# A change to a kernel

A Trainium2 kernel in Tile for eight cores. Each change is traced through the code before it is run; then its result is given, and at the end why.

## The inputs

From the reference program:

~~~python
kernel_name = 'mk_audio_tower_d1_tok_audfeat512_r4_8caf32'
~~~

The reference program's inputs, by name, type and shape, before any split over the cores:

~~~text
x: bfloat16 [16, 375, 64]
L0_tok_kernel: bfloat16 [9, 64, 128]
L0_tok_bias: bfloat16 [128]
L0_attn_Wq: bfloat16 [128, 128]
L0_attn_bq: bfloat16 [128]
L0_attn_Wk: bfloat16 [128, 128]
L0_attn_bk: bfloat16 [128]
L0_attn_Wo: bfloat16 [128, 128]
L0_attn_bo: bfloat16 [128]
L0_attn_gamma: bfloat16 [128]
L0_attn_beta: bfloat16 [128]
L0_ffn_Wq: bfloat16 [512, 128]
L0_ffn_bq: bfloat16 [512]
L0_ffn_ln_g: bfloat16 [64]
L0_ffn_ln_b: bfloat16 [64]
L0_ffn_keys0: bfloat16 [64, 32]
L0_ffn_keys1: bfloat16 [64, 32]
L0_ffn_expert_down: bfloat16 [4096, 128]
L0_ffn_expert_up: bfloat16 [4096, 128]
~~~

## The kernel

This version passes the check below. Lines that stand in the diff are not repeated here, as marked.

~~~python
import math
import concourse.bass as bass
from concourse import mybir
F32 = mybir.dt.float32
BF = mybir.dt.bfloat16
FH = mybir.dt.float16
I32 = mybir.dt.int32
OP = mybir.AluOpType
AF = mybir.ActivationFunctionType
AX = mybir.AxisListType
NB = 2
TILES = [(0, 128), (128, 128), (256, 112)]
L = 367
LP = 368
WIN = [(0, 218), (0, 346), (128, 239)]
WIN24 = [(0, 140), (116, 152), (244, 123)]
HALF_W = (90, 84, 12)
NEG = -1.0e9
CR = 384.0
IDX = 2.0 ** -22
def input_shard_spec():
    return {"x": (("core_a", "core_b", "hbm"), None, None)}
def kernel(tc, ins, outs):
    nc = tc.nc
    out = outs[0]
    V, S, G, T = nc.vector, nc.scalar, nc.gpsimd, nc.tensor
    PS = bass.MemoryType.PSUM
# ... lines 28 to 34 stand in the diff
        psv = es.enter_context(tc.tile_pool(name="psv", bufs=2, space=PS))
        def bank(shape, dt=F32):
            return psa.tile(shape, dt, name="bka", tag="bka")
        def bankq(shape, dt=F32):
# ... lines 39 to 44 stand in the diff
        xs = []
        for b in range(NB):
            t = cst.tile([128, 3, 128], BF, name=f"xs{b}")
            base = x[b, 0:1, :]
            def win(r0, rows, base=base):
                return bass.AP(base.tensor, base.offset + 64 * r0, [(64, rows), (1, 128)])
            nc.sync.dma_start(out=t[:, 0, :], in_=win(0, 128))
            nc.scalar.dma_start(out=t[:, 1, :], in_=win(128, 128))
            nc.sync.dma_start(out=t[0:118, 2, :], in_=win(256, 118))
            xs.append(t)
        kern = ins["L0_tok_kernel"]
        Wc = cst.tile([128, 4, 128], BF, name="Wc")
        Wc8 = cst.tile([128, 128], BF, name="Wc8")
        kfl = kern[:, :, :].rearrange("k c f -> (k c) f")
        nc.scalar.dma_start(out=Wc[:], in_=kfl[0:512, :].rearrange("(a p) f -> p a f", p=128))
        nc.scalar.dma_start(out=Wc8[64:128, :], in_=kfl[512:576, :])
        def bcast_load(name, n, eng):
            t = cst.tile([128, n], BF, name="bc_" + name)
            eng.dma_start(out=t[:], in_=ins[name][:].partition_broadcast(128))
            return t
        def col_load(name, eng):
            t = cst.tile([128, 1], BF, name="col_" + name)
            eng.dma_start(out=t[:], in_=ins[name][:].rearrange("(p o) -> p o", o=1))
            return t
        def row_load(name, n, eng):
            t = cst.tile([1, n], BF, name="row_" + name)
            eng.dma_start(out=t[:], in_=ins[name][:].rearrange("(o n) -> o n", o=1))
            return t
        tokb = bcast_load("L0_tok_bias", 128, nc.sync)
        aWq = cst.tile([128, 128], BF, name="aWq")
        aWk = cst.tile([128, 128], BF, name="aWk")
        aWo = cst.tile([128, 128], BF, name="aWo")
        nc.sync.dma_start(out=aWq[:], in_=ins["L0_attn_Wq"][:, :])
        nc.sync.dma_start(out=aWk[:], in_=ins["L0_attn_Wk"][:, :])
        nc.sync.dma_start(out=aWo[:], in_=ins["L0_attn_Wo"][:, :])
        abq = col_load("L0_attn_bq", nc.sync)
        abo = row_load("L0_attn_bo", 128, nc.sync)
        gam = bcast_load("L0_attn_gamma", 128, nc.sync)
        bet = bcast_load("L0_attn_beta", 128, nc.sync)
        fWq = cst.tile([128, 4, 128], BF, name="fWq")
        nc.sync.dma_start(out=fWq[:], in_=ins["L0_ffn_Wq"][:, :].rearrange("(c p) d -> p c d", p=128))
        fbq = cst.tile([128, 4], BF, name="fbq")
        gb = cst.tile([128, 2], BF, name="gb")
        with nc.allow_non_contiguous_dma(reason="small vectors"):
            nc.sync.dma_start(out=fbq[:], in_=ins["L0_ffn_bq"][:].rearrange("(c p) -> p c", p=128))
            for h2 in range(2):
                nc.sync.dma_start(out=gb[64 * h2:64 * h2 + 64, 0:1], in_=ins["L0_ffn_ln_g"][:].rearrange("(p o) -> p o", o=1))
                nc.sync.dma_start(out=gb[64 * h2:64 * h2 + 64, 1:2], in_=ins["L0_ffn_ln_b"][:].rearrange("(p o) -> p o", o=1))
        keys = cst.tile([64, 2, 32], BF, name="keys")
        nc.sync.dma_start(out=keys[:, 0, :], in_=ins["L0_ffn_keys0"][:, :])
        nc.sync.dma_start(out=keys[:, 1, :], in_=ins["L0_ffn_keys1"][:, :])
        edn = cst.tile([128, 128], BF, name="edn")
        eup = cst.tile([128, 128], BF, name="eup")
        nc.sync.dma_start(out=edn[:], in_=ins["L0_ffn_expert_down"][0:128, :])
        nc.sync.dma_start(out=eup[:], in_=ins["L0_ffn_expert_up"][0:128, :])
        ones_f = cst.tile([128, 512], F32, name="ones_f")
        V.memset(ones_f[:], 1.0)
        ones = cst.tile([128, 512], BF, name="ones")
        V.memset(ones[:], 1.0)
        ident = cst.tile([128, 128], BF, name="ident")
        G.affine_select(ident[:], ones[:, 0:128], [[-1, 128]], OP.is_equal, 0.0, base=0, channel_multiplier=1)
        identh = cst.tile([128, 128], FH, name="identh")
        G.tensor_copy(identh[:], ident[:])
        xT = []
        xq = []
        for b in range(NB):
            t = cst.tile([128, 384], BF, name=f"xT{b}")
            q = cst.tile([128, 384], BF, name=f"xq{b}")
            G.memset(t[:, 374:384], 0.0)
            G.memset(q[:, 374:384], 0.0)
            xT.append(t)
            xq.append(q)
        mhalf = cst.tile([128, 4], F32, name="mhalf")
        V.memset(mhalf[:, 0:1], -0.5)
        V.memset(mhalf[:, 1:2], 0.5)
        V.memset(mhalf[:, 2:3], 1e-5)
        V.memset(mhalf[:, 3:4], 20.0 * math.log(2.0))
        mh8 = cst.tile([128, 8], F32, name="mh8")
        V.memset(mh8[:], -0.5)
        ph8 = cst.tile([128, 8], F32, name="ph8")
        V.memset(ph8[:], 0.5)
        def rstd_nmr(mv, n, k, name):
            ve = wk.tile([128, k], F32, name="ve" + name)
            r = wk.tile([128, k], F32, name="rs" + name)
            G.tensor_scalar(ve[0:n, :], mv[0:n, :, 1], 1e-5, 1.0, OP.add, OP.mult)
# ... lines 130 to 135 stand in the diff
                T.transpose(tp[:, r0:r0 + n], xs[b][0:n, j, :], ident[0:n, 0:n])
            V.tensor_copy(xT[b][:, 0:374], tp[:])
            S.activation(xq[b][:, 0:374], tp[:], AF.Square)
            wsp = bank([128, 4])
            for j, (t0, n) in enumerate(TILES):
                for k in range(4):
                    T.matmul(wsp[0:n, j:j + 1], xq[b][:, t0 + 2 * k:t0 + 2 * k + n], ones[:, 0:1], start=(k == 0), stop=False)
                T.matmul(wsp[0:n, j:j + 1], xq[b][64:128, t0 + 7:t0 + 7 + n], ones[64:128, 0:1], start=False, stop=True)
            cv = bank([128, 3, 128])
            for j, (t0, n) in enumerate(TILES):
                for k in range(4):
                    T.matmul(cv[0:n, j, :], xT[b][:, t0 + 2 * k:t0 + 2 * k + n], Wc[:, k, :], start=(k == 0), stop=False)
                T.matmul(cv[0:n, j, :], xT[b][64:128, t0 + 7:t0 + 7 + n], Wc8[64:128, :], start=False, stop=True)
            ws = wk.tile([128, 3], F32, name="ws")
            V.memset(ws[:], 1.0)
            V.tensor_scalar(ws[:, 0:2], wsp[:, 0:2], 0.0, None, OP.max)
            V.tensor_scalar(ws[0:112, 2:3], wsp[0:112, 2:3], 0.0, None, OP.max)
            wn = wk.tile([128, 3], F32, name="wn")
            G.tensor_tensor(wn[:], ws[:], ph8[:, 0:3], OP.pow)
            sc = wk.tile([128, 3], F32, name="sc")
            V.tensor_scalar(sc[:], wn[:], 1e-7, 1.0, OP.add, OP.max)
            rc = wk.tile([128, 3], F32, name="rc")
            V.reciprocal(rc[:], sc[:])
            V.tensor_scalar(sc[:], rc[:], 1.0 / (1.0 + 1e-7), None, OP.mult)
            th = wk.tile([128, 3, 128], F32, name="th")
            h = cst.tile([128, 3, 128], F32, name=f"h{b}")
            z = cst.tile([128, 3, 128], FH, name=f"z{b}")
            st = wk.tile([128, 3, 6], F32, name="st")
# ... lines 164 to 170 stand in the diff
                V.bn_aggr(mv[0:n, j, :], st[0:n, j, :])
            r = rstd_nmr(mv, 128, 3, "1")
            tz = bank([128, LP], FH)
            zT = cst.tile([128, LP], FH, name=f"zT{b}")
            for j, (t0, n) in enumerate(TILES):
                V.tensor_scalar(z[0:n, j, :], h[0:n, j, :], mv[0:n, j, 0:1], r[0:n, j:j + 1], OP.subtract, OP.mult)
                T.transpose(tz[:, t0:t0 + n], z[0:n, j, :], identh[0:n, 0:n])
            V.tensor_copy(zT[:], tz[:])
            hb = cst.tile([128, 3, 128], F32, name=f"hb{b}")
            for j, (t0, n) in enumerate(TILES):
                G.tensor_tensor(hb[0:n, j, :], h[0:n, j, :], bet[0:n, :], OP.add)
            hs.append(hb)
            zs.append(z)
            zTs.append(zT)
        tokenizer(0)
        wqt = bank([128, 2, 128], BF)
        T.transpose(wqt[:, 0, :], aWq[:], ident[:])
        T.transpose(wqt[:, 1, :], aWk[:], ident[:])
        wT = cst.tile([128, 2, 128], BF, name="wT")
        V.tensor_copy(wT[:], wqt[:])
        ap_ = bank([128, 132])
        T.matmul(ap_[:, 0:128], wT[:, 0, :], wT[:, 1, :], start=True, stop=True)
        T.matmul(ap_[:, 128:129], wT[:, 1, :], abq[:], start=True, stop=True)
        Am = cst.tile([128, 128], FH, name="Am")
        cvec = cst.tile([128, 1], F32, name="cvec")
        isq = 1.0 / math.sqrt(128.0)
        V.tensor_scalar(Am[:], ap_[:, 0:128], isq, None, OP.mult)
        V.tensor_scalar(cvec[:], ap_[:, 128:129], isq, None, OP.mult)
        masters = []
        zero = cst.tile([128, 346], BF, name="zero")
        G.memset(zero[:], 0.0)
        for i, hw in enumerate(HALF_W):
            m = cst.tile([128, 346], BF, name=f"mast{i}")
            G.affine_select(m[:], zero[:], [[1, 346]], OP.is_ge, NEG, base=-128 + hw, channel_multiplier=-1)
# ... lines 205 to 216 stand in the diff
        G.affine_select(Cm[:], o64[:], [[-64, 2], [0, 64]], OP.is_ge, 0.0, base=0, channel_multiplier=1)
        G.affine_select(Cm[:], Cm[:], [[64, 2], [0, 64]], OP.is_ge, 0.0, base=63, channel_multiplier=-1)
        Cmf = Cm[:].rearrange("p a b -> p (a b)")
        V.tensor_tensor(Cmf, Cmf, ident[:], OP.add)
        wqp = bank([128, 512])
        for c in range(4):
            T.matmul(wqp[:, 128 * c:128 * c + 128], fWq[:, c, :], Cmf, start=True, stop=True)
        WqcT = cst.tile([128, 512], FH, name="WqcT")
        V.tensor_copy(WqcT[:], wqp[:])
        bqp = bank([1, 512])
        for c in range(4):
            T.matmul(bqp[:, 128 * c:128 * c + 128], fbq[:, c:c + 1], Cmf, start=True, stop=True)
        bqr = cst.tile([1, 512], FH, name="bqr")
        V.tensor_copy(bqr[:], bqp[:])
        Mh = cst.tile([128, 4, 16], BF, name="Mh")
        G.affine_select(Mh[:], ones[:, 0:64].rearrange("p (c r) -> p c r", c=4), [[128, 4], [-32, 16]], OP.is_ge, 0.0, base=0, channel_multiplier=1)
        G.affine_select(Mh[:], Mh[:], [[-128, 4], [32, 16]], OP.is_ge, 0.0, base=31, channel_multiplier=-1)
# ... lines 234 to 253 stand in the diff
        V.tensor_reduce(kn[:], kf[:], AX.X, OP.add)
        V.tensor_scalar(kn[:], kn[:], 1e-24, None, OP.max)
        kr = cst.tile([64, 2], F32, name="kr")
        G.tensor_tensor(kr[:], kn[:], mh8[0:64, 0:2], OP.pow)
        k4 = cst.tile([64, 2, 2, 32], F32, name="k4")
        for h2 in range(2):
            V.tensor_tensor(k4[:, h2], keys[:], kr[:].unsqueeze(2).to_broadcast([64, 2, 32]), OP.mult)
        identf = cst.tile([128, 128], F32, name="identf")
        V.tensor_copy(identf[:], ident[:])
        kTp = bank([128, 64])
        T.transpose(kTp[:], k4[:].rearrange("p a b c -> p (a b c)"), identf[0:64, 0:64])
        KB = cst.tile([128, 4, 64], FH, name="KB")
        V.memset(KB[:], 0.0)
        kblk = cst.tile([64, 2, 64], FH, name="kblk")
        V.memset(kblk[:], 0.0)
        for gi in range(4):
            sl = slice(32 * gi, 32 * gi + 32)
            V.tensor_scalar(KB[sl, gi, :], kTp[sl, :], gbf[sl, 0:1], None, OP.mult)
# ... lines 272 to 292 stand in the diff
        ii = cst.tile([128, 64], I32, name="ii")
        G.iota(ii[:], [[1, 64]], base=0, channel_multiplier=0)
        irow = cst.tile([1, 8, 64], BF, name="irow")
        V.tensor_scalar(irow[:], ii[0:1, :].unsqueeze(1).to_broadcast([1, 8, 64]), 31.5, IDX, OP.subtract, OP.mult)
# ... lines 297 to 304 stand in the diff
        G.affine_select(SM[:, :, 7:135:8], ones[:, 0:128].rearrange("p (a b) -> p a b", a=8), [[-1, 8], [-8, 16]], OP.is_equal, 0.0, base=0, channel_multiplier=1)
        edp = bank([128, 128], BF)
        T.transpose(edp[:], edn[:], ident[:])
# ... lines 308 to 349 stand in the diff
                for w in range(3):
                    G.tensor_scalar(dg[0:n, w, 0:n], ident[0:n, 0:n], rz[0:n, w:w + 1], 1.0 / 3.0, OP.mult, OP.mult)
                pt = bank([128, 3, 128])
                pts = wk.tile([128, 3, 128], FH, name="pts")
                blks = []
                for kb in range(3):
                    lo, hi = max(c0, 128 * kb), min(c0 + cw, 128 * kb + 128)
                    if lo < hi:
                        assert lo == 128 * kb
                        blks.append((kb, lo - c0, hi - lo))
                for kb, lo, ks in blks:
                    for w in range(3):
                        src = E24[0:n, lo:lo + ks] if w == 2 else E2[0:n, w, lo:lo + ks]
                        T.matmul(pt[0:ks, kb, 0:n], src, dg[0:n, w, 0:n], start=(w == 0), stop=(w == 2))
                full = [kb for kb, lo, ks in blks if ks == 128]
                S.activation(pts[:, full[0]:full[-1] + 1, 0:n], pt[:, full[0]:full[-1] + 1, 0:n], AF.Copy)
                for kb, lo, ks in blks:
                    if ks < 128:
                        V.tensor_copy(pts[0:ks, kb, 0:n], pt[0:ks, kb, 0:n])
                rp = bank([128, 128])
                T.matmul(rp[0:n, :], ones[0:1, 0:n], abo[:], start=True, stop=False)
                T.matmul(rp[0:n, :], identh[0:n, 0:n], z[0:n, j, :], start=False, stop=False)
                for i, (kb, lo, ks) in enumerate(blks):
                    T.matmul(rp[0:n, :], pts[0:ks, kb, 0:n], zo[0:ks, kb, :], start=False, stop=(i == len(blks) - 1))
                st = wk.tile([128, 6], F32, name="st2")
                mv = wk.tile([128, 1, 2], F32, name="mv2")
                V.bn_stats(st[0:n, :], rp[0:n, :])
                V.bn_aggr(mv[0:n, 0, :], st[0:n, :])
                r = rstd_nmr(mv, n, 1, "2")
                y = wk.tile([128, 128], F32, name="y")
                V.tensor_scalar(y[0:n, :], rp[0:n, :], mv[0:n, 0, 0:1], r[0:n, 0:1], OP.subtract, OP.mult)
                y2 = wk.tile([128, 128], F32, name="y2")
                G.tensor_tensor(y2[0:n, :], y[0:n, :], gam[0:n, :], OP.mult)
                h1 = wk.tile([128, 128], F32, name="h1")
                G.tensor_tensor(h1[0:n, :], y2[0:n, :], hb[0:n, j, :], OP.add)
                h1b = cst.tile([128, 128], FH, name=f"h1b{b}{j}")
                S.activation(h1b[0:n, :], h1[0:n, :], AF.Copy)
                h1s[b, j] = h1b
                st3 = wk.tile([128, 6], F32, name="st3")
                mv3 = wk.tile([128, 1, 2], F32, name="mv3")
                V.bn_stats(st3[0:n, :], h1[0:n, :])
                V.bn_aggr(mv3[0:n, 0, :], st3[0:n, :])
                r3 = rstd_nmr(mv3, n, 1, "3")
                z2 = wk.tile([128, 128], FH, name="z2")
                V.tensor_scalar(z2[0:n, :], h1[0:n, :], mv3[0:n, 0, 0:1], r3[0:n, 0:1], OP.subtract, OP.mult)
                tz = bank([128, 128], FH)
                T.transpose(tz[:, 0:n], z2[0:n, :], identh[0:n, 0:n])
                S.activation(z2T[:, t0:t0 + n], tz[:, 0:n], AF.Copy)
        gTs = {}
# ... lines 399 to 441 stand in the diff
                T.matmul(d, ones[0:1, 0:n], Crow[:, 1, :], start=False, stop=False, skip_group_check=True)
                T.matmul(d, ones[0:1, 0:n], irowf, start=False, stop=True, skip_group_check=True)
            return vp
        def gelu(b):
# ... lines 446 to 452 stand in the diff
        def topk(b, j, vp):
            t0, n = TILES[j]
            vv = vp[:].rearrange("p (h s e) -> p h s e", h=8, s=2)
            tt = wk.tile([128, 8, 2, 16], F32, name="tt")
            sr = wk.tile([128, 16, 64], F32, name="sr")
            srv = sr[:].rearrange("p (h s) e -> p h s e", s=2)
            pairs = [(h, s) for h in range(8) for s in range(2)]
            for h, s in pairs:
                V.max(tt[0:n, h, s, 0:8], vv[0:n, h, s, :])
            for h, s in pairs:
                V.match_replace(srv[0:n, h, s, :], tt[0:n, h, s, 0:8], vv[0:n, h, s, :], -1e9)
            for h, s in pairs:
                V.max(tt[0:n, h, s, 8:16], srv[0:n, h, s, :])
            cd = wk.tile([128, 8, NC_], F32, name="cd")
            o = 0
            for i0, i1, w in CAND:
                m = i1 - i0
                for hh in (slice(0, 4), slice(4, 8)) if m == 1 and w > 8 else (slice(0, 8),):
                    nh = hh.stop - hh.start
                    if m == 1:
                        dst = cd[0:n, hh, o:o + w]
                        a0 = tt[0:n, hh, 0, i0:i0 + 1].to_broadcast([n, nh, w])
                        a1 = tt[0:n, hh, 1, 0:w]
                    elif w == 1:
                        dst = cd[0:n, hh, o:o + m]
                        a0 = tt[0:n, hh, 0, i0:i1]
                        a1 = tt[0:n, hh, 1, 0:1].to_broadcast([n, nh, m])
                    else:
                        dst = cd[0:n, hh, o:o + m * w].rearrange("p h (a b) -> p h a b", b=w)
                        a0 = tt[0:n, hh, 0, i0:i1].unsqueeze(3).to_broadcast([n, nh, m, w])
                        a1 = tt[0:n, hh, 1, 0:w].unsqueeze(2).to_broadcast([n, nh, m, w])
                    G.tensor_tensor(dst, a0, a1, OP.add)
                o += m * w
            ff = wk.tile([128, 8, 16], F32, name="ff")
            cd2 = wk.tile([128, 8, NC_], F32, name="cd2")
            for h in range(8):
                V.max(ff[0:n, h, 0:8], cd[0:n, h, :])
            for h in range(8):
                V.match_replace(cd2[0:n, h, :], ff[0:n, h, 0:8], cd[0:n, h, :], -1e9)
            for h in range(8):
                V.max(ff[0:n, h, 8:16], cd2[0:n, h, :])
            return ff
        ygs = {}
        def scatter(b, j, ff):
            t0, n = TILES[j]
            fl = ff[:].rearrange("p h k -> p (h k)")
            r1 = wk.tile([128, 128], F32, name="r1")
            dd = wk.tile([128, 128], F32, name="dd")
            hl = wk.tile([128, 3, 128], FH, name="hl")
            g1 = wk.tile([128, 128], F32, name="g1")
            G.tensor_scalar(r1[0:n, :], fl[0:n, :], CR, 1.0, OP.add, OP.mult)
            G.tensor_scalar(r1[0:n, :], r1[0:n, :], -CR, 1.0, OP.add, OP.mult)
            G.tensor_tensor(dd[0:n, :], fl[0:n, :], r1[0:n, :], OP.subtract)
            G.tensor_scalar(g1[0:n, :], dd[0:n, :], 1.0 / IDX, 59.5, OP.mult, OP.add)
            G.tensor_scalar(r1[0:n, :], g1[0:n, :], 1.5 * 2.0 ** 26, 1.0, OP.add, OP.mult)
            G.tensor_scalar(hl[0:n, 0, :], r1[0:n, :], -1.5 * 2.0 ** 26, 1.0, OP.add, OP.mult)
            G.tensor_tensor(hl[0:n, 1, :], g1[0:n, :], hl[0:n, 0, :], OP.subtract)
            df = wk.tile([128, 8, 16], F32, name="df")
            G.tensor_tensor(df[0:n], ff[0:n], ff[0:n, :, 0:1].to_broadcast([n, 8, 16]), OP.subtract)
            w = wk.tile([128, 8, 16], F32, name="w")
            S.activation(w[0:n], df[0:n], AF.Exp)
            zs_ = wk.tile([128, 8], F32, name="zs_")
            V.tensor_reduce(zs_[0:n, :], w[0:n], AX.X, OP.add)
# ... lines 516 to 522 stand in the diff
            S.activation(ht[:, :, 0:n], tp[:, :, 0:n], AF.Copy)
            oh = wk.tile([128, 16, 16, 8], FH, name="oh")
            ol = wk.tile([128, 8, 128], FH, name="ol")
            ng = n // 8
            V.tensor_tensor(oh[:, 0:ng], ht[:, 0, 0:n].rearrange("p (g t) -> p g t", t=8).unsqueeze(2).to_broadcast([128, ng, 16, 8]), CH[:, 0:ng], OP.is_equal)
            V.tensor_tensor(ol[:, :, 0:n], ht[:, 1:2, 0:n].to_broadcast([128, 8, n]), CL[:, :, 0:n], OP.is_equal)
            ow = wk.tile([128, 8, 128], FH, name="ow")
            G.tensor_tensor(ow[:, :, 0:n], ol[:, :, 0:n], ht[:, 2:3, 0:n].to_broadcast([128, 8, n]), OP.mult)
# ... lines 531 to 548 stand in the diff
            S.activation(ysb[0:n, :], op_[0:n, :], AF.Copy)
            ev = cst.tile([128, 8, 128], BF, name=f"ev{b}{j}")
            with tc.collective(replica_groups=[list(range(8))], shared_outs=[ev[0:n]], sems=1) as cc:
                (recv,) = cc.sems
                inc = cc.remote_dma_broadcast_einops(ev[0:n], ysb[0:n, :], remote_sem=recv, repeat="R p f -> S p R f")
# ... lines 554 to 566 stand in the diff
~~~

## The check

Each version is built for the chip and then run in the instruction-level simulator with its race detector on. The run must end, and the outputs must be finite and agree with the reference within bounds. A version can fail by a data race, a semaphore race, a deadlock, NaN or inf, wrong values, a read of memory that it has not written, or a refusal by the build. The simulator fills memory that was never written with NaN and refuses most reads of bytes that still belong to an earlier tile. Tile gives a tile its slot at its first write; tiles of one tag take their slots in the order in which the code first writes them, while other ready work may be reordered; a deadlock over slots is found when the kernel is built.

## Change 1, to the kernel above

~~~diff
--- before.py
+++ after.py
@@ -28,7 +28,7 @@
     from contextlib import ExitStack
     with ExitStack() as es:
         cst = es.enter_context(tc.tile_pool(name="cst", bufs=1))
-        wk = es.enter_context(tc.tile_pool(name="wk", bufs=2))
+        wk = es.enter_context(tc.tile_pool(name="wk", bufs=3))
         psa = es.enter_context(tc.tile_pool(name="psa", bufs=2, space=PS))
         psq = es.enter_context(tc.tile_pool(name="psq", bufs=1, space=PS))
         pss = es.enter_context(tc.tile_pool(name="pss", bufs=1, space=PS))
@@ -39,6 +39,8 @@
             return psq.tile(shape, dt, name="bkq", tag="bkq")
         def banks(shape, dt=F32):
             return pss.tile(shape, dt, name="bks", tag="bks")
+        def bankv(shape, dt=F32):
+            return psv.tile(shape, dt, name="V", tag="V")
         def nosync(after, before):
             tc.add_manual_dep(after.ins, before.ins.name, mybir.DependencyInfo(mybir.DependencyClass.NoSync, mybir.DependencyReason.DATA), reason="order")
         x = ins["x"]
@@ -130,6 +132,7 @@
             G.tensor_tensor(r[0:n, :], ve[0:n, :], mh8[0:n, 0:k], OP.pow)
             return r
         hs, zs, zTs = [], [], []
+        lasttanh = [None]
         def tokenizer(b):
             tp = bank([128, 374], BF)
             for j, (r0, n) in enumerate(((0, 128), (128, 128), (256, 118))):
@@ -164,7 +167,7 @@
             mv = wk.tile([128, 3, 2], F32, name="mv")
             V.memset(mv[:], 1.0)
             for j, (t0, n) in enumerate(TILES):
-                S.activation(th[0:n, j, :], cv[0:n, j, :], AF.Tanh, scale=sc[0:n, j:j + 1])
+                lasttanh[0] = S.activation(th[0:n, j, :], cv[0:n, j, :], AF.Tanh, scale=sc[0:n, j:j + 1])
                 V.tensor_tensor(th[0:n, j, :], th[0:n, j, :], tokb[0:n, :], OP.add)
                 V.tensor_scalar(h[0:n, j, :], th[0:n, j, :], 0.0, None, OP.max)
                 V.bn_stats(st[0:n, j, :], h[0:n, j, :])
@@ -205,12 +208,13 @@
             G.affine_select(m[:], m[:], [[-1, 346]], OP.is_ge, NEG, base=128 + hw, channel_multiplier=1)
             masters.append(m)
         E24s = {}
-        for b in range(NB):
-            for j in range(3):
-                e = cst.tile([128, WIN[j][1]], FH, name=f"e24_{b}_{j}")
-                G.memset(e[:], 0.0)
+        for j in range(3):
+            e = cst.tile([128, WIN[j][1]], FH, name=f"e24_{j}")
+            G.memset(e[:], 0.0)
+            for b in range(NB):
                 E24s[b, j] = e
         tokenizer(1)
+        nosync(lasttanh[0], S.preload_act_table_set("natural_log_exp_and_others"))
         Cm = cst.tile([128, 2, 64], BF, name="Cm")
         o64 = cst.tile([128, 2, 64], BF, name="o64")
         V.memset(o64[:], -1.0 / 64.0)
@@ -234,20 +238,23 @@
         Mv = cst.tile([128, 4, 8, 2], BF, name="Mv")
         G.affine_select(Mv[:], o64[:].rearrange("p a b -> p (a b)")[:, 0:64].rearrange("p (c r t) -> p c r t", c=4, t=2), [[128, 4], [-64, 8], [0, 2]], OP.is_ge, 0.0, base=0, channel_multiplier=1)
         G.affine_select(Mv[:], Mv[:], [[-128, 4], [64, 8], [0, 2]], OP.is_ge, 0.0, base=63, channel_multiplier=-1)
-        V.tensor_scalar(Mv[:], Mv[:], -1.0, None, OP.mult)
         gbf = cst.tile([128, 2], F32, name="gbf")
         V.tensor_copy(gbf[:], gb[:])
         g2 = cst.tile([128, 3], F32, name="g2")
         V.tensor_tensor(g2[:, 0:1], gbf[:, 0:1], gbf[:, 0:1], OP.mult)
         V.scalar_tensor_tensor(g2[:, 1:2], gbf[:, 0:1], 2.0, gbf[:, 1:2], OP.mult, OP.mult)
         V.tensor_tensor(g2[:, 2:3], gbf[:, 1:2], gbf[:, 1:2], OP.mult)
-        S2s = cst.tile([128, 4, 16], BF, name="S2s")
+        MS = cst.tile([128, 4, 32], BF, name="MS")
+        V.tensor_scalar(MS[:, :, 0:16], Mv[:].rearrange("p c a b -> p c (a b)"), -1.0, None, OP.mult)
         S1s = cst.tile([128, 4, 16], FH, name="S1s")
-        V.tensor_scalar(S2s[:], Mh[:], g2[:, 0:1], None, OP.mult)
+        V.tensor_scalar(MS[:, :, 16:32], Mh[:], g2[:, 0:1], None, OP.mult)
         V.tensor_scalar(S1s[:], Mh[:], g2[:, 1:2], None, OP.mult)
-        SelT = cst.tile([16, 512], BF, name="SelT")
-        G.affine_select(SelT[:], ones[0:16, :], [[1, 512]], OP.is_ge, 0.0, base=0, channel_multiplier=-32)
-        G.affine_select(SelT[:], SelT[:], [[-1, 512]], OP.is_ge, 0.0, base=31, channel_multiplier=32)
+        SelT = cst.tile([32, 512], BF, name="SelT")
+        SelU = cst.tile([32, 512], BF, name="SelU")
+        for t, p0 in ((SelT, 0), (SelU, 16)):
+            G.affine_select(t[:], ones[0:32, :], [[1, 512]], OP.is_ge, 0.0, base=32 * p0, channel_multiplier=-32)
+            G.affine_select(t[:], t[:], [[-1, 512]], OP.is_ge, 0.0, base=31 - 32 * p0, channel_multiplier=32)
+        G.tensor_tensor(SelT[:], SelT[:], SelU[:], OP.add)
         kf = cst.tile([64, 2, 32], F32, name="kf")
         V.tensor_tensor(kf[:], keys[:], keys[:], OP.mult)
         kn = cst.tile([64, 2], F32, name="kn")
@@ -272,21 +279,26 @@
         for gi in range(2):
             sl = slice(32 * gi, 32 * gi + 32)
             V.tensor_copy(kblk[sl, gi, :], kTp[sl, :])
-        bbc = cst.tile([64, 16], FH, name="bbc")
-        V.tensor_scalar(bbc[:], ones[0:64, 0:16], gbf[0:64, 1:2], None, OP.mult)
-        bbp = bank([16, 132])
+        bbc = cst.tile([64, 128], FH, name="bbc")
+        V.tensor_scalar(bbc[:], ones[0:64, 0:128], gbf[0:64, 1:2], None, OP.mult)
+        bbp = bank([128, 144])
         T.matmul(bbp[:, 0:128], bbc[:], kblk[:].rearrange("p a b -> p (a b)"), start=True, stop=True)
         Mpar = cst.tile([64, 8, 2], F32, name="Mpar")
         G.affine_select(Mpar[:], ones_f[0:64, 0:16].rearrange("p (a b) -> p a b", b=2), [[0, 8], [-32, 2]], OP.is_ge, 0.0, base=0, channel_multiplier=1)
         G.affine_select(Mpar[:], Mpar[:], [[0, 8], [32, 2]], OP.is_ge, 0.0, base=31, channel_multiplier=-1)
-        T.matmul(bbp[:, 128:129], Mpar[:].rearrange("p a b -> p (a b)"), g2[0:64, 2:3], start=True, stop=True)
-        S0 = cst.tile([16, 1], F32, name="S0")
-        V.tensor_copy(S0[:], bbp[:, 128:129])
-        BB = cst.tile([16, 8, 128], BF, name="BB")
-        V.tensor_copy(BB[:], bbp[:, 0:128].unsqueeze(1).to_broadcast([16, 8, 128]))
+        G.tensor_tensor(Mpar[:].rearrange("p a b -> p (a b)"), Mpar[:].rearrange("p a b -> p (a b)"), g2[0:64, 2:3].to_broadcast([64, 16]), OP.mult)
+        T.matmul(bbp[:, 128:144], ones_f[0:64, 0:128], Mpar[:].rearrange("p a b -> p (a b)"), start=True, stop=True)
+        S0 = cst.tile([128, 16], F32, name="S0")
+        V.tensor_copy(S0[:], bbp[:, 128:144])
+        BB = cst.tile([64, 8, 128], FH, name="BB")
+        BB1 = cst.tile([64, 8, 128], FH, name="BB1")
+        S.activation(BB1[32:64], bbp[32:64, 0:128].unsqueeze(1).to_broadcast([32, 8, 128]), AF.Copy)
         BBv = BB[:].rearrange("p a (b c) -> p (a b) c", b=2)
-        G.affine_select(BBv, BBv, [[-1, 16], [0, 64]], OP.is_equal, 0.0, base=0, channel_multiplier=1)
+        BB1v = BB1[:].rearrange("p a (b c) -> p (a b) c", b=2)
+        G.affine_select(BBv[32:64], BB1v[32:64], [[-1, 16], [0, 64]], OP.is_equal, 0.0, base=0, channel_multiplier=1)
+        G.affine_select(BB1v[32:64], BB1v[32:64], [[-1, 16], [0, 64]], OP.is_equal, 0.0, base=-16, channel_multiplier=1)
         BBf = BB[:].rearrange("p a b -> p (a b)")
+        G.tensor_tensor(BBf[32:64, :], BBf[32:64, :], BB1[32:64].rearrange("p a b -> p (a b)"), OP.add)
         Crow = cst.tile([1, 2, 512], BF, name="Crow")
         V.memset(Crow[:, 0, :], CR)
         V.memset(Crow[:, 1, :], -CR)
@@ -297,8 +309,7 @@
         irowf = irow[:].rearrange("p a b -> p (a b)")
         CH = cst.tile([128, 16, 16, 8], FH, name="CH")
         CL = cst.tile([128, 8, 128], FH, name="CL")
-        for g in range(16):
-            G.tensor_scalar(CH[:, g], ii[:, 0:16].unsqueeze(2).to_broadcast([128, 16, 8]), 8.0, 0.0, OP.mult, OP.add)
+        G.tensor_scalar(CH[:], ii[:, 0:16].unsqueeze(1).unsqueeze(3).to_broadcast([128, 16, 16, 8]), 8.0, 0.0, OP.mult, OP.add)
         V.tensor_scalar(CL[:], ii[:, 0:8].unsqueeze(2).to_broadcast([128, 8, 128]), 3.5, None, OP.subtract)
         SM = cst.tile([128, 8, 136], FH, name="SM")
         G.memset(SM[:], 0.0)
@@ -308,42 +319,48 @@
         ednT = cst.tile([128, 128], BF, name="ednT")
         V.tensor_copy(ednT[:], edp[:])
         h1s, z2Ts = {}, []
-        def attention(b):
-            z, zT, hb = zs[b], zTs[b], hs[b]
+        GTs, zos = [], []
+        def att_pre(b):
+            zT = zTs[b]
             gp = bank([128, LP])
             T.matmul(gp[:], Am[:], zT[:], start=True, stop=True)
-            GT = wk.tile([128, LP], FH, name="GT")
+            GT = cst.tile([128, LP], FH, name=f"GT{b}")
             S.activation(GT[:], gp[:], AF.Identity, bias=cvec[:, 0:1])
             zop = bank([128, 3, 128])
-            zo = wk.tile([128, 3, 128], FH, name="zo")
+            zo = cst.tile([128, 3, 128], FH, name=f"zo{b}")
             for j, (t0, n) in enumerate(TILES):
                 T.matmul(zop[0:n, j, :], zT[:, t0:t0 + n], aWo[:], start=True, stop=True)
             V.tensor_copy(zo[:, 0:2, :], zop[:, 0:2, :])
             V.tensor_copy(zo[0:112, 2, :], zop[0:112, 2, :])
-            z2T = cst.tile([128, LP], FH, name=f"z2T{b}")
-            z2Ts.append(z2T)
-            for j, (t0, n) in enumerate(TILES):
+            GTs.append(GT)
+            zos.append(zo)
+            z2Ts.append(cst.tile([128, LP], FH, name=f"z2T{b}"))
+        def attention(b, j):
+            z, zT, hb, GT, zo, z2T = zs[b], zTs[b], hs[b], GTs[b], zos[b], z2Ts[b]
+            for j, (t0, n) in ((j, TILES[j]),):
                 c0, cw = WIN[j]
                 d0, dw = WIN24[j]
                 u0 = c0 - t0 + 128
                 ud = d0 - t0 + 128
-                sp = psv.tile([128, 1024], F32, name="V", tag="V")
-                regs = ((sp[0:n, 0:cw], c0, cw, u0, masters[0]),
-                        (sp[0:n, 512:512 + cw], c0, cw, u0, masters[1]),
-                        (sp[0:n, 346:346 + dw], d0, dw, ud, masters[2]))
+                spa = bank([128, 512])
+                spb = bank([128, 512])
+                regs = ((spa[0:n, 0:cw], c0, cw, u0, masters[0]),
+                        (spb[0:n, 0:cw], c0, cw, u0, masters[1]),
+                        (spa[0:n, 346:346 + dw], d0, dw, ud, masters[2]))
                 for dst, cc, w, u, m in regs:
                     T.matmul(dst, ident[:, 0:n], m[:, u:u + w], start=True, stop=False)
                     T.matmul(dst, GT[:, t0:t0 + n], zT[:, cc:cc + w], start=False, stop=True)
                 nm = wk.tile([128, 3], F32, name="nm")
-                V.tensor_reduce(nm[0:n, 0:2], sp[0:n, :].rearrange("p (a b) -> p a b", a=2)[:, :, 0:cw], AX.X, OP.max, negate=True)
-                V.tensor_reduce(nm[0:n, 2:3], sp[0:n, 346:346 + dw], AX.X, OP.max, negate=True)
+                V.tensor_reduce(nm[0:n, 0:1], spa[0:n, 0:cw], AX.X, OP.max, negate=True)
+                V.tensor_reduce(nm[0:n, 2:3], spa[0:n, 346:346 + dw], AX.X, OP.max, negate=True)
+                V.tensor_reduce(nm[0:n, 1:2], spb[0:n, 0:cw], AX.X, OP.max, negate=True)
                 E2 = wk.tile([128, 2, 346], FH, name="E2")
                 E24 = E24s[b, j]
                 zz = wk.tile([128, 3], F32, name="zz")
                 off = d0 - c0
-                S.activation(E2[0:n, 0, 0:cw], sp[0:n, 0:cw], AF.Exp, bias=nm[0:n, 0:1], accum_out=zz[0:n, 0:1])
-                S.activation(E2[0:n, 1, 0:cw], sp[0:n, 512:512 + cw], AF.Exp, bias=nm[0:n, 1:2], accum_out=zz[0:n, 1:2])
-                S.activation(E24[0:n, off:off + dw], sp[0:n, 346:346 + dw], AF.Exp, bias=nm[0:n, 2:3], accum_out=zz[0:n, 2:3])
+                S.activation(E2[0:n, 0, 0:cw], spa[0:n, 0:cw], AF.Exp, bias=nm[0:n, 0:1], accum_out=zz[0:n, 0:1])
+                S.activation(E2[0:n, 1, 0:cw], spb[0:n, 0:cw], AF.Exp, bias=nm[0:n, 1:2], accum_out=zz[0:n, 1:2])
+                S.activation(E24[0:n, off:off + dw], spa[0:n, 346:346 + dw], AF.Exp, bias=nm[0:n, 2:3], accum_out=zz[0:n, 2:3])
                 rz = wk.tile([128, 3], F32, name="rz")
                 V.reciprocal(rz[0:n, :], zz[0:n, :])
                 dg = wk.tile([128, 3, 128], FH, name="dg")
@@ -399,43 +416,51 @@
         def queries(b, j):
             t0, n = TILES[j]
             zt = z2Ts[b][:, t0:t0 + n]
-            qp = bank([128, 4, 128])
+            qp = bankq([128, 4, 128])
             for c in range(4):
                 T.matmul(qp[:, c, 0:n], bqr[:, 128 * c:128 * c + 128], ones[0:1, 0:n], start=True, stop=False)
                 T.matmul(qp[:, c, 0:n], WqcT[:, 128 * c:128 * c + 128], zt, start=False, stop=True)
             q = wk.tile([128, 4, 128], FH, name="q")
             q2 = wk.tile([128, 4, 128], BF, name="q2")
+            S.activation(q2[:, :, 0:n], qp[:, :, 0:n], AF.Square)
             S.activation(q[:, :, 0:n], qp[:, :, 0:n], AF.Copy)
-            S.activation(q2[:, :, 0:n], qp[:, :, 0:n], AF.Square)
-            stp = bank([16, 3, 128])
-            for i, (sel, src) in enumerate(((Mv[:].rearrange("p c a b -> p c (a b)"), q2), (S2s[:], q2), (S1s[:], q))):
-                for c in range(4):
-                    T.matmul(stp[:, i, 0:n], sel[:, c, :], src[:, c, 0:n], start=(c == 0), stop=(c == 3))
-            lv = wk.tile([16, 128], F32, name="lv")
-            rs = wk.tile([16, 128], F32, name="rs")
-            S.activation(lv[:, 0:n], stp[:, 0, 0:n], AF.Ln, bias=mhalf[0:16, 2:3])
-            S.activation(rs[:, 0:n], lv[:, 0:n], AF.Exp, scale=-0.5)
-            n2 = wk.tile([16, 128], F32, name="n2")
-            V.tensor_tensor(n2[:, 0:n], stp[:, 1, 0:n], rs[:, 0:n], OP.mult)
-            V.tensor_tensor(n2[:, 0:n], stp[:, 2, 0:n], n2[:, 0:n], OP.add)
-            V.tensor_tensor(n2[:, 0:n], n2[:, 0:n], rs[:, 0:n], OP.mult)
-            V.tensor_scalar(n2[:, 0:n], n2[:, 0:n], S0[:, 0:1], 1e-24, OP.add, OP.max)
-            ln2 = wk.tile([16, 128], F32, name="ln2")
-            be = wk.tile([16, 128], BF, name="be")
-            al = wk.tile([16, 128], BF, name="al")
-            S.activation(ln2[:, 0:n], n2[:, 0:n], AF.Ln, scale=2.0 ** 40)
-            S.activation(be[:, 0:n], ln2[:, 0:n], AF.Exp, scale=-0.5, bias=mhalf[0:16, 3:4])
-            V.tensor_tensor(al[:, 0:n], be[:, 0:n], rs[:, 0:n], OP.mult)
-            abp = bank([128, 4, 128])
+            stp = bankq([128, 48])
             for c in range(4):
-                T.matmul(abp[:, c, 0:n], SelT[:, 128 * c:128 * c + 128], al[:, 0:n], start=True, stop=True)
+                T.matmul(stp[0:n, 0:32], q2[:, c, 0:n], MS[:, c, :], start=(c == 0), stop=(c == 3))
+            for c in range(4):
+                T.matmul(stp[0:n, 32:48], q[:, c, 0:n], S1s[:, c, :], start=(c == 0), stop=(c == 3))
+            lv = wk.tile([128, 16], F32, name="lv")
+            ab32 = wk.tile([128, 2, 16], F32, name="ab32")
+            rs = wk.tile([128, 16], F32, name="rs")
+            S.activation(lv[0:n, :], stp[0:n, 0:16], AF.Ln, bias=mhalf[0:n, 2:3])
+            S.activation(rs[0:n, :], lv[0:n, :], AF.Exp, scale=-0.5)
+            n2 = wk.tile([128, 16], F32, name="n2")
+            V.tensor_tensor(n2[0:n, :], stp[0:n, 16:32], rs[0:n, :], OP.mult)
+            V.tensor_tensor(n2[0:n, :], stp[0:n, 32:48], n2[0:n, :], OP.add)
+            G.tensor_tensor(n2[0:n, :], n2[0:n, :], rs[0:n, :], OP.mult)
+            G.tensor_tensor(n2[0:n, :], n2[0:n, :], S0[0:n, :], OP.add)
+            G.tensor_scalar(n2[0:n, :], n2[0:n, :], 1e-24, 1e30, OP.max, OP.min)
+            ln2 = wk.tile([128, 16], F32, name="ln2")
+            S.activation(ln2[0:n, :], n2[0:n, :], AF.Ln, scale=2.0 ** 40)
+            S.activation(ab32[0:n, 1, :], ln2[0:n, :], AF.Exp, scale=-0.5, bias=mhalf[0:n, 3:4])
+            G.tensor_tensor(ab32[0:n, 0, :], ab32[0:n, 1, :], rs[0:n, :], OP.mult)
+            ab = wk.tile([128, 2, 2, 16], BF, name="ab")
+            G.tensor_scalar(ab[0:n, :, 0, :], ab32[0:n], 1.0, 0.0, OP.mult, OP.add)
+            G.tensor_tensor(ab[0:n, :, 1, :], ab32[0:n], ab[0:n, :, 0, :], OP.subtract)
+            abq = bankq([64, 128], BF)
+            T.transpose(abq[:, 0:n], ab[0:n].rearrange("p a b c -> p (a b c)"), ident[0:n, 0:n])
+            abT = wk.tile([64, 128], BF, name="abT")
+            S.activation(abT[:, 0:n], abq[:, 0:n], AF.Copy)
+            abp = bankq([128, 4, 128])
+            for c in range(4):
+                T.matmul(abp[:, c, 0:n], SelT[:, 128 * c:128 * c + 128], abT[0:32, 0:n], start=True, stop=True)
             qh = wk.tile([128, 4, 128], FH, name="qh")
             V.tensor_tensor(qh[:, :, 0:n], q[:, :, 0:n], abp[:, :, 0:n], OP.mult)
-            vp = psv.tile([128, 1024], F32, name="V", tag="V")
+            vp = bankv([128, 1024])
             KBf = KB[:].rearrange("p a b -> p (a b)")
             for hf in range(2):
                 d = vp[0:n, 512 * hf:512 * hf + 512]
-                T.matmul(d, be[:, 0:n], BBf[:, 512 * hf:512 * hf + 512], start=True, stop=False, skip_group_check=True)
+                T.matmul(d, abT[32:64, 0:n], BBf[32:64, 512 * hf:512 * hf + 512], start=True, stop=False, skip_group_check=True)
                 for c in (2 * hf, 2 * hf + 1):
                     T.matmul(vp[0:n, 256 * c:256 * c + 256], qh[:, c, 0:n], KBf, start=False, stop=False, skip_group_check=True)
                 T.matmul(d, ones[0:1, 0:n], Crow[:, 0, :], start=False, stop=False, skip_group_check=True)
@@ -446,7 +471,8 @@
             ip = bank([128, LP])
             T.matmul(ip[:], ednT[:], z2Ts[b][:], start=True, stop=True)
             g = cst.tile([128, LP], FH, name=f"gT{b}")
-            S.activation(g[:], ip[:], AF.Gelu)
+            ge = S.activation(g[:], ip[:], AF.Gelu)
+            nosync(ge, S.preload_act_table_set("natural_log_exp_and_others"))
             gTs[b] = g
         CAND = [(0, 1, 16), (1, 2, 8), (2, 3, 5), (3, 4, 4), (4, 5, 3), (5, 8, 2), (8, 16, 1)]
         NC_ = sum((i1 - i0) * w for i0, i1, w in CAND)
@@ -516,7 +542,7 @@
             rz = wk.tile([128, 8], F32, name="rz8")
             V.reciprocal(rz[0:n, :], zs_[0:n, :])
             G.tensor_tensor(hl[0:n, 2, :].rearrange("p (h k) -> p h k", h=8), w[0:n], rz[0:n, :].unsqueeze(2).to_broadcast([n, 8, 16]), OP.mult)
-            tp = bank([128, 3, 128], FH)
+            tp = banks([128, 3, 128], FH)
             for i in range(3):
                 T.transpose(tp[:, i, 0:n], hl[0:n, i, :], identh[0:n, 0:n])
             ht = wk.tile([128, 3, 128], FH, name="ht")
@@ -531,18 +557,18 @@
             raw = wk.tile([128, 16, 64], FH, name="raw")
             ng = n // 8
             for hf in range(2):
-                rp = bank([128, 8, 64])
+                rp = banks([128, 8, 64])
                 gs = list(range(8 * hf, min(8 * hf + 8, ng)))
                 for g in gs:
                     T.matmul(rp[:, g - 8 * hf, :], oh[:, g].rearrange("p a b -> p (a b)"), ow[:, :, 8 * g:8 * g + 8], start=True, stop=True)
                 S.activation(raw[:, gs[0]:gs[-1] + 1, :], rp[:, 0:len(gs), :], AF.Copy)
-            wt = bank([128, 16, 8])
+            wt = banks([128, 16, 8])
             for tk in range(8):
                 for lo in range(8):
                     T.matmul(wt[:, 0:ng, tk], SM[:, tk, 7 - lo:135 - lo], raw[:, 0:ng, 8 * lo + tk], start=(lo == 0), stop=(lo == 7))
             ct = wk.tile([128, 128], FH, name="ct")
             V.tensor_tensor(ct[:, 0:n], wt[:].rearrange("p g t -> p (g t)")[:, 0:n], gTs[b][:, t0:t0 + n], OP.mult)
-            op_ = bank([128, 128])
+            op_ = banks([128, 128])
             T.matmul(op_[0:n, :], ident[0:n, 0:n], h1s[b, j][0:n, :], start=True, stop=False)
             T.matmul(op_[0:n, :], ct[:, 0:n], eup[:], start=False, stop=True)
             ysb = cst.tile([128, 128], BF, name=f"ysb{b}{j}")
@@ -554,13 +580,23 @@
                 cc.wait_inc(recv, inc, acquire=[ev[0:n]])
             nv = min(n, L - t0)
             nc.sync.dma_start(out=out[b::2, t0:t0 + nv, :].rearrange("r t d -> t r d"), in_=ev[0:nv])
-        attention(0)
-        attention(1)
-        gelu(0)
-        gelu(1)
-        pend = []
-        for b in range(NB):
-            for j in range(3):
-                vp = queries(b, j)
-                ff = topk(b, j, vp)
-                scatter(b, j, ff)
+        tiles = [(b, j) for b in range(NB) for j in range(3)]
+        att_pre(0)
+        attention(0, 0)
+        vps, ffs = {}, {}
+        vps[0] = queries(0, 0)
+        attention(0, 1)
+        att_pre(1)
+        for k in range(6):
+            b, j = tiles[k]
+            if k + 1 < 6:
+                b1, j1 = tiles[k + 1]
+                vps[k + 1] = queries(b1, j1)
+            if k + 2 < 6:
+                attention(*tiles[k + 2])
+                if tiles[k + 2][1] == 2:
+                    gelu(tiles[k + 2][0])
+            if k >= 1:
+                scatter(*tiles[k - 1], ffs[k - 1])
+            ffs[k] = topk(b, j, vps[k])
+        scatter(*tiles[5], ffs[5])
~~~

### Trace

1. Hunks in order.
 - `wk` gets bufs 3. `bankv` is added over `psv`, tag `V`.
 - `lasttanh` records a tanh. `preload_act_table_set` is called after `tokenizer(1)` and after each gelu, with `nosync` edges.
 - `E24s`: one `e24_{j}` serves both b.
 - `S2s` and the negated `Mv` become `MS` [128,4,32]. `SelT` grows to 32 rows, helped by `SelU`.
 - `bbc` is [64,128], `bbp` [128,144], `S0` [128,16]; `BB`/`BB1` [64,8,128] use rows 32:64 only.
 - `CH` is made by one instruction.
 - `attention` splits into `att_pre(b)` and `attention(b, j)`. Scores move from tag `V` to two `bka` tiles, `spa` and `spb`.
 - `queries` uses `bkq`, computes statistics with tokens on partitions, and transposes hi/lo pairs into `abT`.
 - `scatter` uses `bks`. The main loop becomes a pipeline.

2. PSUM space. Tag `V` is 1024 fp32 = 2 banks, 2 slots = 4 banks; `bka` 2, `bkq` 1, `bks` 1. The total is 8 of 8. `bbp` is 144×4 = 576 bytes, `stp` 192, and `spa` is used to 346+152 = 498 columns of 512. Everything fits its bank.

3. SBUF space. The large `wk` tags are `sr` 4096, `oh` 4096, `ol`/`ow`/`raw` 2048 each, `cd`/`cd2` 1600 each (NC_ = 16+8+5+4+3+6+8 = 50), `th` 1536, `E2` 1384, `q`/`q2`/`qh` 1024 each, and about 10 KiB of others. That is near 34 KiB, so three slots take about 103 KiB. The `cst` tiles shown are led by `ev` 6×2048 and come to roughly 60 to 70 KiB. The usable limit is about 208 KiB; the margin is tens of KiB.

4. `nosync(lasttanh[0], S.preload_act_table_set(...))`. Could the edge form a cycle? The helper passes `after.ins` and `before.ins.name`. If the edge makes the preload follow the tanh, it agrees with code order. If it makes the tanh follow the preload, the preload has no data operand, so it depends on nothing and can go first. Neither reading makes a cycle from printed lines. The Trainium skill's ScalarE page says a load is placed before any activation that needs one, so an ill-timed preload costs time, not values. How the builder treats an edge to a later instruction is not shown; this stays a small risk.

5. `E24s[b, j] = e` for both b. Would b=1 see b=0's data? Each b writes `E24[0:n, off:off+dw]` with the same off, dw and n for a given j, so the zero part stays zero and the window is fully overwritten. The b=1 Exp must follow the b=0 matmuls that read `src`; it is the same tile, so that WAR is tracked. Closed.

6. Statistics. `Mv` holds -1/64 in its blocks; `MS[:, :, 0:16]` = Mv × -1 = 1/64, and `MS[:, :, 16:32]` is the old S2s. `stp[0:n, 0:32]` = q2ᵀ·MS over four c, start at c=0; then columns 32:48 with q and S1s. The second start clears the bank's bits, not its data, and the first group has finished by then: the values in 0:32 stay. `n2` uses 16:32 times rs, plus 32:48, times rs, plus S0: the former formula. Each VectorE instruction has one PSUM operand, and GpSimd touches only SBUF tiles.

7. `S0`. `Mpar` is multiplied by `g2[0:64,2:3]`, then ones_f[0:64,0:128]ᵀ·Mpar gives all 128 rows the 16 sums that used to be a column. The second start in `bbp` comes after a completed single-matmul group. Closed.

8. `ab` order. `ab32` [n, (al, be), 16]; `ab` [n, (al, be), (hi, lo), 16]. Flattened to 64 and transposed: rows 0:16 al hi, 16:32 al lo, 32:48 be hi, 48:64 be lo. `SelT` with p0=0 takes 32p ≤ i ≤ 32p+31, empty for p ≥ 16 as i < 512. `SelU` has bases 512 and -481, so 32(p-16) ≤ i ≤ 32(p-16)+31, empty for p < 16. Their sum adds hi and lo for each block. `abT[0:32]` meets 32 rows of SelT.

9. `BB`. `BB1[32:64]` is filled from `bbp[32:64, 0:128]`, whose rows are all alike. The selects use `base=0` and `base=-16`, `channel_multiplier=1`, on a slice starting at partition 32. Is the channel index counted from the slice or from partition 0? From the slice, row r of 0..15 keeps pair r and row 16+r keeps pair r, matching be hi and lo. From partition 0, both selects would keep nothing and the beta term would vanish. No printed line settles it, and the Trainium skill does not say; the base of 0 for the first half fits slice counting. The first select reads BB1 before the second overwrites it, and the tile WAR orders them. Rows 0:32 of BB and BB1 are never written, and no line reads them: the matmul uses `BBf[32:64, ...]`, the add uses 32:64.

10. The bias matmul takes `abT[32:64, 0:n]` (bf16) with `BBf[32:64]` (fp16). Is a mixed pair legal? The earlier `bqr` (fp16) with `ones` (bf16) is the same mixture of 16-bit types. K=32 at partition 32 is row tile 1, both operands aligned. The PSUM page warns of two row tiles writing one bank at once. Within half 0 the order is row tile 1, two K=128 matmuls using all rows, then K=1 matmuls at row 0; the full-array ones stand between. Half 1 starts with row tile 1 in another bank. Before it, `abp` from row 0 is again another bank. Closed.

11. Names. Inside `queries`, `abq` is a local PSUM tile; the outer `abq` is read earlier at top level. The bf16 transpose writes n = 128 or 112 columns, an even unit-step run, so every pair fills an aligned word.

12. Attention slots. `spa`, `spb`, `pt`, `rp`, `tz` share two `bka` slots. `spa` gets region 0, then region 2 with its own start; region 0's group has already stopped. `pt` needs the slot of `spa` or `spb` released, and that needs only the reduces and Exps. `rp` needs the other of the two, `tz` needs the slot of `pt` or `rp`. No tile waits on a later one.

13. `bkq`, one slot: qp is freed by q2 and q, stp by lv and the two V multiplies, abq by abT, abp by qh. `bks`: tp by ht, each rp by raw, wt by ct, op_ by ysb. Chains go forward only; ct needs gT from `bka`, and nothing in `bka` needs scatter.

14. Pipeline. Before the loop: att_pre(0), attention(0,0), queries(0,0), attention(0,1), att_pre(1).
 - k=0: queries tile 1, attention tile 2, gelu(0), topk 0. Tag `V` holds vp0 and vp1.
 - k=1: queries tile 2 takes vp0's slot, freed by topk 0; attention(1,0); scatter 0 with gTs[0] present.
 - k=3: attention of tile 5, gelu(1). k=4: scatter of tile 3 with gTs[1] present.
 - k=5: no new query; scatter 4, topk 5, then scatter 5.
 
 `z2T` columns 128+128+112 = 368 are all written before gelu reads them. Each ff is read by the next scatter, three slots available.

15. `CH`: `ii[:, 0:16]` viewed as [128,1,16,1] broadcast to [128,16,16,8] is the same content as the former 16 instructions, with three free dims.

16. Weighing: no deadlock, unwritten read or illegal operand follows from the printed lines. The riskiest access is the select on rows 32:64 of `BB`, closed by `base=0` and `base=-16` if channels count from the slice; if not, wrong values would follow. Second is the preload edge. The forecast is a pass.

Verdict before the run: it passes the check (chance of passing: 77 in 100).

### Result

The version failed with a data race.

~~~text
concourse.bass_interp.WorkerRaceCondition: Worker process crashed during simulation: 1 (exit code 1), 2 (exit code 1), 3 (exit code 1), 4 (exit code 1), 5 (exit code 1), 6 (exit code 1), 7 (exit code 1), 8 (exit code 1)
Worker 1 raised bass_rust.PsumBankConflict: PSUM bank conflict (core 0): PE WRITE(V_630) and the earlier PE WRITE(V_630) both use PSUM bank 4, partitions 0-31, and nothing orders them: the earlier instruction is PE instruction #298 and engine PE is only synchronized with PE instructions through #296. PSUM collision: two Tensor Engine matmuls from different row tiles (stationary operands at SBUF partitions 32 and 0, tiling mode 32x128) write the same PSUM bank quadrant (partitions 0-127 and 0-127) without ordering. The PE array runs different row tiles of one tiling mode concurrently; on trn2 t [cut]
Prior Instruction I-631 :  PE Matmult out=[dt.float32@V_630_set:[[1024, 128], [1, 512]]] in=[dt.float16@BB_476_set+32768:[[1024, 32], [1, 512]], dt.bfloat16@abT_621_set+4096:[[128, 32], [1, 128]]] start_tensor_calc=True stop_tensor_calc=False tile_size=(32, 128) tile_position=(32, 0) ldweights=False  layer=timed_kernel
Current Instruction I-634 :  PE Matmult out=[dt.float32@V_630_set:[[1024, 128], [1, 512]]] in=[dt.bfloat16@Crow_482_set:[[1024, 1], [1, 512]], dt.bfloat16@ones_158_set:[[512, 1], [1, 128]]] start_tensor_calc=False stop_tensor_calc=False tile_size=(32, 128) tile_position=(0, 0) ldweights=False  layer=timed_kernel
Prior Instruction Traceback:
File "kernel.py", line 587, in kernel
vps[0] = queries(0, 0)
File "kernel.py", line 463, in queries
T.matmul(d, abT[32:64, 0:n], BBf[32:64, 512 * hf:512 * hf + 512], start=True, stop=False, skip_group_check=True)
~~~

## Trying a fix

The message, cut after "on trn2 t", pairs I-631 with I-634 on V_630, bank 4. I-631 is the new bias matmul, `abT[32:64, 0:n]` with `BBf[32:64, ...]`: tile_position (32, 0). I-634 multiplies `ones[0:1, 0:n]` with `Crow`: position (0, 0). The two `KBf` matmuls stand between, but they give no completion wait: PE is synchronized only through #296, while the earlier write is #298. Step 10 wrongly let them close the hazard. Moving the beta operands from partition 0 to 32 set it off; the closing `irowf` matmul and both halves share it. All 32-row writers of a half must use one row tile. Moving `Crow`, `irow` and their `ones` row to partition 32 does so and leaves the `abT` layout alone. No other printed bank mixes 32-row tiles within one tile's lifetime.

~~~diff
--- before.py
+++ after.py
@@ -300,12 +300,12 @@
         BBf = BB[:].rearrange("p a b -> p (a b)")
         G.tensor_tensor(BBf[32:64, :], BBf[32:64, :], BB1[32:64].rearrange("p a b -> p (a b)"), OP.add)
-        Crow = cst.tile([1, 2, 512], BF, name="Crow")
-        V.memset(Crow[:, 0, :], CR)
-        V.memset(Crow[:, 1, :], -CR)
+        Crow = cst.tile([64, 2, 512], BF, name="Crow")
+        V.memset(Crow[32:33, 0, :], CR)
+        V.memset(Crow[32:33, 1, :], -CR)
         ii = cst.tile([128, 64], I32, name="ii")
         G.iota(ii[:], [[1, 64]], base=0, channel_multiplier=0)
-        irow = cst.tile([1, 8, 64], BF, name="irow")
-        V.tensor_scalar(irow[:], ii[0:1, :].unsqueeze(1).to_broadcast([1, 8, 64]), 31.5, IDX, OP.subtract, OP.mult)
-        irowf = irow[:].rearrange("p a b -> p (a b)")
+        irow = cst.tile([64, 8, 64], BF, name="irow")
+        V.tensor_scalar(irow[32:33], ii[32:33, :].unsqueeze(1).to_broadcast([1, 8, 64]), 31.5, IDX, OP.subtract, OP.mult)
+        irowf = irow[32:33].rearrange("p a b -> p (a b)")
         CH = cst.tile([128, 16, 16, 8], FH, name="CH")
         CL = cst.tile([128, 8, 128], FH, name="CL")
@@ -464,7 +464,7 @@
                 for c in (2 * hf, 2 * hf + 1):
                     T.matmul(vp[0:n, 256 * c:256 * c + 256], qh[:, c, 0:n], KBf, start=False, stop=False, skip_group_check=True)
-                T.matmul(d, ones[0:1, 0:n], Crow[:, 0, :], start=False, stop=False, skip_group_check=True)
-                T.matmul(d, ones[0:1, 0:n], Crow[:, 1, :], start=False, stop=False, skip_group_check=True)
-                T.matmul(d, ones[0:1, 0:n], irowf, start=False, stop=True, skip_group_check=True)
+                T.matmul(d, ones[32:33, 0:n], Crow[32:33, 0, :], start=False, stop=False, skip_group_check=True)
+                T.matmul(d, ones[32:33, 0:n], Crow[32:33, 1, :], start=False, stop=False, skip_group_check=True)
+                T.matmul(d, ones[32:33, 0:n], irowf, start=False, stop=True, skip_group_check=True)
             return vp
         def gelu(b):
~~~

In each half the K=32 matmul and the three K=1 matmuls now share tile position (32, 0), so no two 32-row tiles meet in a bank. `ones` and `ii` already hold row 32, every element of `Crow` and `irow` that is read is written, and the bytes per partition stay the same. The values added are unchanged. The run stopped at the first query, so later faults may be hidden: the channel count of the `BB` selects and the preload edges. A pass is likely. Chance of passing: 85 in 100.

The patched version passed the check.

The run confirms that with the `Crow`, `irow` and bias writers of each half in row tile 32 the check passes, preload edges included; it was not run on a chip. The patch cures the fault: no bank of `vp` is written from two different 32-row tiles any more. The try's "must use one row tile" is too strong: a real ordering between them would also do. No other printed place needs it.

## Why change 1 failed

The deciding rule is the message's, and the Trainium skill's PSUM page agrees: different row tiles may not write one bank at once, and software must order them. Before the change `be` was a [16, 128] tile from partition 0, like `ones[0:1]`, and that protected these lines. The PSUM page measured such writes as error 1004 or silently wrong sums; it does not say whether the full-array matmuls would separate the two on a chip.

The trace in hindsight. Step 10 went wrong. It cited the warning about two row tiles in one bank, then closed with "the full-array ones stand between". That full-array matmuls order the tiles around them was assumed; Tile gives two TensorE accesses to one PSUM bank within one tile queue order only, and no wait. The printed code showed all that was needed: `abT[32:64, 0:n]` and `ones[0:1, 0:n]` both feed `d`.

Step 9's worry about channel counting on a slice was not reached by the failing run. The patched version keeps both selects on rows 32:64 and its outputs agree within bounds. That fits counting from the slice, but the values of `L0_ffn_ln_b` are not shown, so how much a lost beta term would have moved the outputs is unknown. Step 13's "two V multiplies" that free `stp` are one multiply and one add; the release it describes still holds. Step 16 ranked the select and the preload edge as the risks and left out the real fault.

To carry over. When a matmul operand moves to another start partition, list every matmul that writes the same PSUM bank with its row tile; two small-K writes of one tiling mode from different row tiles into the same PSUM bank quadrant need a real ordering, and full-array matmuls between them did not count as one for the detector here.
